# A change to a kernel

A Trainium2 kernel in raw Bass. Each change is traced through the code before it is run; then its result is given, and at the end why.

## The inputs

From the reference program:

~~~python
kernel_name = 'mk_gnn_preln_d2_gnn_r8_5d20ee'
~~~

The reference program's inputs, by name, type and shape:

~~~text
x: float32 [6250, 48]
src: int32 [200000]
dst: int32 [200000]
edge_attr_40: float32 [200000, 40]
edge_weight: float32 [200000]
node_type_119: int32 [6250]
node_vec: float32 [6250]
L0_gnn_Wq: float32 [4, 48, 48]
L0_gnn_gq: float32 [4, 48]
L0_gnn_bq: float32 [4, 48]
L0_gnn_Wk: float32 [4, 48, 48]
L0_gnn_gk: float32 [4, 48]
L0_gnn_bk: float32 [4, 48]
L0_gnn_Wm: float32 [4, 48, 48]
L0_gnn_Wu: float32 [4, 96, 48]
L0_gnn_go: float32 [4, 48]
L0_gnn_bo: float32 [4, 48]
L0_gnn_F1W: float32 [40, 48]
L0_gnn_F1b: float32 [48]
L0_gnn_F2W: float32 [48, 48]
L0_gnn_F2b: float32 [48]
L0_gnn_gn: float32 [48]
L0_gnn_bn: float32 [48]
L0_gnn_emb: float32 [119, 32]
L0_gnn_adapt: float32 [32, 32]
~~~

## The kernel

This version passes the check below. Parts that the changes do not touch are left out, as marked.

~~~python
from contextlib import ExitStack
import concourse.bass as bass
from concourse import mybir
F32, BF16, F16, FP8 = mybir.dt.float32, mybir.dt.bfloat16, mybir.dt.float16, mybir.dt.float8e4
I32, I16 = mybir.dt.int32, mybir.dt.int16
ALU, ACT, AX = mybir.AluOpType, mybir.ActivationFunctionType, mybir.AxisListType
ds = bass.ds
N, E, H, RBF, L, G, NELEM = 6250, 200000, 48, 40, 4, 32, 119
CUT, KSTEP, ALPHA = 6.0, 5, 0.8
P = 128
NB = -(-N // P)
TAIL = N - (NB - 1) * P
NPAD = NB * P
CAP = P
EP = 125
# ... lines 16 to 21 left out
NS = 8
HG = 16
SC = ET // NS
# ... lines 25 to 47 left out
def build(nc, x, src, dst, edge_attr_40, edge_weight, node_type_119, node_vec, Wq, gq, bq, Wk, gk, bk, Wm, Wu, go,
# ... lines 49 to 51 left out
    SOURCES = nc.dram_tensor("edge_source_blocks", (2, SC, NS // 2 * EP), BF16)
# ... lines 53 to 64 left out
    with ctx:
# ... lines 66 to 70 left out
        s_hot, s_bst = sem("first_place_hots"), sem("first_place_sources_marked")
        s_found, s_looked = sem("place_cells_counted_bases_found"), sem("place_bases_looked_up_and_step_before_done")
        s_kept, s_keys = sem("rows_in_dram"), [sem(f"key_rows_loaded_{k}") for k in range(2)]
        s_srcrows = [sem(f"source_rows_loaded_{k}") for k in range(2)]
# ... lines 75 to 78 left out
        s_init, s_ends, s_clear = sem("weights_loaded"), sem("edge_ends_loaded"), sem("grid_cleared")
# ... lines 80 to 149 left out
        s_hots = [[sem(f"hots_loaded_{p}_{i}") for i in range(3)] for p in range(2)]
        s_slots = [sem(f"slots_loaded_{p}") for p in range(2)]
        def scope():
            return ExitStack()
        def sb(stack, name, shape, dt=F32):
            return stack.enter_context(nc.sbuf_tensor(name, shape, dt))
        X = sb(ctx, "X", [P, NB, H])
        HA = sb(ctx, "HA", [P, NB, DW])
        HN, ACC = HA[:, :, 0:H], HA[:, :, H:DW]
        SMAX = sb(ctx, "SMAX", [P, NB])
        DEG = sb(ctx, "DEG", [P, NB])
        MULT = sb(ctx, "MULT", [P, NB])
        LOGM = sb(ctx, "LOGM", [P, NB])
        STAT = sb(ctx, "STAT", [P, 4, NB])
        iota_f = sb(ctx, "iota_f", [P, P])
        iota_i = sb(ctx, "iota_i", [P, P], I32)
        part_f = sb(ctx, "part_f", [P, 1])
        part_i = sb(ctx, "part_i", [P, 1], I32)
        ident = sb(ctx, "ident", [P, P])
        ident8 = sb(ctx, "ident8", [P, P], FP8)
        ones8 = sb(ctx, "ones8", [P, 1], FP8)
        ones_row = sb(ctx, "ones_row", [1, P])
        half_pi = sb(ctx, "half_pi", [P, 1])
        zero1 = sb(ctx, "zero1", [P, 1])
        small_var = sb(ctx, "small_var", [P, 1])
        LP = sb(ctx, "LP", [P, 6, L, H])
        GN = sb(ctx, "GN", [P, 2, H])
        WQK = sb(ctx, "WQK", [H, L, 2 * H])
        WM = sb(ctx, "WM", [H, L, H])
        WU2 = sb(ctx, "WU2", [H, L, H])
        WUF = sb(ctx, "WUF", [2 * H, L, H])
        n_extra = sb(ctx, "n_extra", [1, 1], I32)
        n_all = sb(ctx, "n_all", [1, 1], I32)
        extra_f = sb(ctx, "extra_f", [P, 1])
        ones16 = sb(ctx, "ones16", [P, 1], BF16)
        ones_f = sb(ctx, "ones_f", [P, 1])
        psum = ctx.enter_context(nc.psum_tensor("psum", [P, 8 * 512], F32))
        def bank(b, n=1):
            return psum[:, b * 512:(b + n) * 512]
        first = ctx.enter_context(scope())
        GT = sb(first, "GT", [P, 3, NB, FW], BF16)
        with first, scope() as st:
            rec_space = sb(st, "rec_space", [P, 4 * NS * 2 * RW])
            rec_rings = rec_space[:, :].rearrange("p (r s j w) -> p r s j w", r=4, s=NS, j=2)
            rec_out = rec_rings[0:EP]
            W1 = rec_space[:, 0:NB * FW].rearrange("p (b w) -> p b w", w=FW)
            zeros = sb(st, "zeros", [P, NB * RW // 3])
            kind_of = sb(st, "kind_of", [P, NB], I32)
            ends = rec_out[:, :, :, :, :].rearrange("p r s j w -> p (r s j w)")[:, 0:3 * ET].bitcast(I32).rearrange("p (k t) -> p k t", k=3)
            src_i, dst_i, tmp_i = (ends[:, k] for k in range(3))
            length = tmp_i.bitcast(F32)
            fields = sb(st, "fields", [EP, ET, 5])
            key_f = sb(st, "key_f", [EP, ET])
            ident_16, ident_h = sb(st, "ident_16", [EP, EP], BF16), sb(st, "ident_h", [EP, EP], F16)
            key_rows = sb(st, "key_rows", [EP, 2, KC * NS * EP], F16)
            key_16, keys_t = key_rows[:, 0, 0:ET], key_rows[0:SC // 2, 1, 0:2 * NS * EP].rearrange("p (c e) -> p c e", c=2)
            F1 = sb(st, "F1", [P, P])
            F1B = sb(st, "F1B", [P, 1])
            F2 = sb(st, "F2", [P, 2 * H])
            home = sb(st, "home", [EP, 3, NS])
            less_block = sb(st, "less_block", [P, 1])
            hist_space = sb(st, "hist_space", [P, NS * NB])
            hist = hist_space[0:NB, :].rearrange("p (s b) -> p s b", s=NS)
            base = sb(st, "base", [P, 4, 2, 2, NB])
            next_base = zeros[:, 0:16 * NB].rearrange("p (q s a b) -> p q s a b", q=4, s=2, a=2)
            bases = (base, next_base)
            source_rows = zeros[:, 16 * NB:16 * NB + 4 * EP].bitcast(BF16).rearrange("p (r e) -> p r e", r=2)
            src_t = key_rows[0:SC // 2, 0, 0:4 * NS // 2 * EP].bitcast(BF16).rearrange("p (c h e) -> p c h e", c=2, h=2)
            cell = sb(st, "cell", [NB, 6, NB])
            cell_i = sb(st, "cell_i", [NB, 2, NB], I32)
            hot_bs, hot_bd = sb(st, "hot_bs", [EP, 2, NB, HG], BF16), sb(st, "hot_bd", [EP, 2, NB, HG], BF16)
            one_bs = hot_bs[:, :, :, :].rearrange("p r b j -> p (r b j)")[:, 0:3 * NS * 64].rearrange("p (r s b) -> p r s b", r=3, s=NS)
            one_bd = hot_bd[:, :, :, :].rearrange("p r b j -> p (r b j)")[:, 0:3 * NS * NB].rearrange("p (r s b) -> p r s b", r=3, s=NS)
            bs_16, bd_16 = sb(st, "bs_16", [EP, ET], BF16), sb(st, "bd_16", [EP, ET], BF16)
            iota_space = sb(st, "iota_space", [P, NB * HG], BF16)
# ... lines 225 to 230 stand in the diff
            junk = sb(st, "junk", [EP, NS * EP], BF16)
            earlier = junk[0:NB, :].bitcast(F32)[:, 0:NS * NB].rearrange("p (s b) -> p s b", s=NS)
            look = sb(st, "look", [EP, NS, 2, NB])
            flat_look = look[:, :, :, :].rearrange("p s a b -> p (s a b)")
            EMB, embT, adapt_sb = flat_look[0:NELEM, 0:2 * G], flat_look[0:G, P:P + NELEM], flat_look[0:G, 2 * P:2 * P + G]
            kind_f, mult_f = flat_look[0:NB, 3 * P:4 * P], flat_look[0:NB, 4 * P:5 * P]
            kind_i = flat_look[0:NB, 5 * P:6 * P].bitcast(I32)
            found = sb(st, "found", [EP, NS, 2])
            rank = sb(st, "rank", [EP, 2, NS])
            slot_a, slot_b, slot_m = (sb(st, n, [EP, NS]) for n in ("slot_a", "slot_b", "slot_m"))
            slot_all = sb(st, "slot_all", [P, SR, NS], I32)
            slot_i = slot_all[0:EP, :, :]
            attr_in = sb(st, "attr_in", [EP, 2, NS, JB, RBF])
            attr_t = sb(st, "attr_t", [P, 2, 4 * EP])
            act_t = sb(st, "act_t", [P, 2, 4 * EP])
        with scope() as st:
            TT = sb(st, "TT", [P, 3, NB, TW], BF16)
            TS, TD = TT[:, :, :, 0:KW], TT[:, :, :, KW:TW]
            with scope() as s2:
                pair_t = sb(s2, "pair_t", [2 * H, 2, GC * P])
                node_t = sb(s2, "node_t", [H, 2, GC * P])
                Z = sb(s2, "Z", [P, NB, H])
                z_sq = sb(s2, "z_sq", [P, 2, GC, H])
                qk_sq = sb(s2, "qk_sq", [P, 2, GC, 2, H])
                qk = sb(s2, "qk", [P, GC, 2, H])
                WT = sb(s2, "WT", [P, NB, TW])
                z_stat = sb(s2, "z_stat", [P, 4, NB])
                qk_stat = sb(s2, "qk_stat", [P, 3, 2 * NB])
            with scope() as s2:
                rec = sb(s2, "rec", [P, 1, RW])
                td_row = sb(s2, "td_row", [P, 3, DW], BF16)
                ts_row = sb(s2, "ts_row", [P, 3, KW], BF16)
                oh = sb(s2, "oh", [P, NG, 3, GC, P], FP8)
                oh_d = sb(s2, "oh_d", [P, GC, P], FP8)
                os32 = sb(s2, "os32", [P, GC, P])
                src_e = sb(s2, "src_e", [P, GC, G])
                gate = sb(s2, "gate", [P, GC, H])
                cw = sb(s2, "cw", [P, 3, GC])
                val = sb(s2, "val", [P, GC, KW])
                xk = sb(s2, "xk", [P, GC, KW])
                runmax = sb(s2, "runmax", [P, P])
                rowmax = sb(s2, "rowmax", [P, 4])
                smax3 = sb(s2, "smax3", [P, 3], BF16)
                S1 = sb(s2, "S1", [P, 1])
                ES = sb(s2, "ES", [P, 2, 1])
                V1 = sb(s2, "V1", [P, 1, KW])
                pick = sb(s2, "pick", [1, 5], I32)
                copied = sb(s2, "copied", [P, RW])
            with scope() as s2:
                recs_g = sb(s2, "recs_g", [P, 2, NB, RW])
                hots = sb(s2, "hots", [P, NG, 3, GC, P], FP8)
                hots_dst = sb(s2, "hots_dst", [P, NG, GC, P], FP8)
                adjs = sb(s2, "adjs", [P, NG, GC, P], FP8)
                att = sb(s2, "att", [P, NG, GC, XW])
                table_g = sb(s2, "table_g", [P, 2, 3, G], BF16)
                src_g = sb(s2, "src_g", [P, GC, G])
                pairs = sb(s2, "pairs", [P, GC, G])
                pair_sum = sb(s2, "pair_sum", [P, 2, GC])
                gates = sb(s2, "gates", [P, GC, KW])
                vals_g = sb(s2, "vals_g", [P, 4, GC, 3, KW])
                sum_g = sb(s2, "sum_g", [P, KW])
                before = sb(s2, "before", [P, P], FP8)
                less_own = sb(s2, "less_own", [P, 1])
                pair_up8 = sb(s2, "pair_up8", [P, P // 2])
                pack = sb(s2, "pack", [P, P // 2 + 1], BF16)
                degrees = sb(s2, "degrees", [P, NB, NB], BF16)
                same = sb(s2, "same", [P, 2, GC, P], FP8)
                counted = sb(s2, "counted", [P, NB])
                repeated = sb(s2, "repeated", [P, 2, NB])
                slots_g = sb(s2, "slots_g", [P, 2, NB, KS], BF16)
                crowded = sb(s2, "crowded", [P, NB, NB], BF16)
            with scope() as s2:
                carry_h = sb(s2, "carry_h", [P, 2, NB, KW])
                vals = sb(s2, "vals", [P, NB, 3, KW])
                xks = sb(s2, "xks", [P, 2, GC, KW])
# ... lines 306 to 345 left out
        def program(name, e):
# ... lines 347 to 353 left out
            def barrier(without=()):
                for who in ENGINES:
                    if who in without:
                        continue
                    if who == name:
                        e.wait_ge(order, count[0])
                        e.drain().then_inc(order, 1)
# ... lines 361 to 404 left out
            def bc(ap, shape):
                return ap.broadcast_to(shape)
# ... lines 407 to 433 left out
            def load_all():
                serial([
# ... lines 436 to 444 left out
                    po(lambda e: e.iota(slot_all[:, :, :].rearrange("p r s -> p (r s)"), pattern=[[1, SR * NS]], base=SPILL - EP * SR * NS,
                                        channel_multiplier=SR * NS)),
                ])
                if name == "sync":
# ... lines 449 to 452 left out
                    for b in range(NB):
                        e.dma_start(rec_rows[b].rearrange("p (g w) -> p g w", g=3), zeros[:, :].unsqueeze(1).broadcast_to([P, 3, NB * RW // 3])).then_inc(s_clear, 16)
                    e.dma_start(rec_over[ZERO], zeros[:, 0:RW]).then_inc(s_clear, 16)
# ... lines 456 to 462 left out
                steps = [
                    po(lambda e: e.iota(iota_i[:, :], pattern=[[1, P]], base=1, channel_multiplier=0)),
                    po(lambda e: e.iota(part_i[:, :], pattern=[[0, 1]], base=0, channel_multiplier=1)),
# ... lines 466 to 532 left out
            def combine_weights():
# ... lines 534 to 537 left out
                serial([
# ... lines 539 to 545 left out
                    v(lambda e: e.tensor_tensor(wqk, wqk, STAT[0:H, 0, 0:2 * L].unsqueeze(2).broadcast_to([H, 2 * L, H]), ALU.subtract)),
                ])
            def mark_fields():
                if name == "vector":
                    e.wait_ge(s_ends, 16 * 3)
                serial([
                    v(lambda e: e.scalar_tensor_tensor(key_f[:, :], length, -1.0, length, ALU.mult, ALU.max)),
                    v(lambda e: e.tensor_scalar(key_f[:, :], key_f[:, :], CUT, None, ALU.min)),
                    a(lambda e: e.activation(key_f[:, :], key_f[:, :], ACT.Sin, bias=half_pi[0:EP, 0:1], scale=-2 * HALF_PI / CUT)),
# ... lines 555 to 566 left out
                serial([
# ... lines 568 to 572 left out
                    v(lambda e: e.tensor_scalar(less_block[:, :], part_f[:, :], 64.0, 64.0, ALU.is_ge, ALU.mult)),
                    v(lambda e: e.tensor_tensor(less_block[:, :], less_block[:, :], part_f[:, :], ALU.subtract)),
# ... lines 575 to 582 left out
                if name == "scalar":
# ... lines 584 to 587 left out
                    last.then_inc(s_kept, 1)
                    e.wait_ge(s_kept, 1)
                    for c in range(2):
                        e.dma_start(KEYS[c * SC // 2:(c + 1) * SC // 2, :], keys_t[:, c, :]).then_inc(s_kept, 16)
# ... lines 592 to 598 left out
            def count_cells():
# ... lines 600 to 608 left out
                if name == "vector":
# ... lines 610 to 612 left out
                    e.tensor_copy(iota_16[:, :, :], iota_f[0:EP, 0:NB].unsqueeze(2).broadcast_to([EP, NB, HG])).then_inc(s_hdve, 1)
                    e.wait_ge(s_hdve, 2)
                    for g in range(groups):
# ... lines 616 to 618 left out
                        e.tensor_tensor(hot_bs[:, g % 2], iota_16[:, :, :], bs_16[:, c0:c0 + HG].unsqueeze(1).broadcast_to([EP, NB, HG]), ALU.is_equal)
                        e.tensor_tensor(hot_bd[:, g % 2], iota_16[:, :, :], bd_16[:, c0:c0 + HG].unsqueeze(1).broadcast_to([EP, NB, HG]), ALU.is_equal).then_inc(s_hdve, 1)
# ... lines 621 to 625 left out
                if name == "scalar":
                    load_edges(0)
                    e.wait_ge(s_kept, 33)
# ... lines 629 to 632 left out
                    last.then_inc(s_kept, 1)
                    e.wait_ge(s_kept, 34)
                    for c in range(2):
                        e.dma_start(SOURCES[:, c * SC // 2:(c + 1) * SC // 2, :].rearrange("h i e -> i h e"), src_t[:, c, :, :]).then_inc(s_kept, 16)
                if name == "tensor":
# ... lines 638 to 645 left out
                    e.wait_ge(s_kept, 1)
# ... lines 647 to 653 left out
                steps = [
# ... lines 655 to 670 left out
                    v(lambda e: e.memset(base[:, :, :, :, :], 0.0)),
# ... lines 672 to 675 left out
                for s in range(2):
                    rows = slice(64 * s, 64 * s + NB)
                    steps.append(v(lambda e, s=s, rows=rows: e.tensor_copy(base[rows, :, s, 0, :], earlier[:, s::2, :])))
                    steps.append(v(lambda e, s=s, rows=rows: e.tensor_copy(base[rows, :, s, 1, :], before.unsqueeze(1).broadcast_to([NB, 4, NB]))))
# ... lines 680 to 695 left out
            def mlp_half(h):
                pair, s0 = h // 2, 4 * (h % 2)
                streams = slice(s0, s0 + 4)
                batch, j0 = 2 * pair // JB, 2 * pair % JB
                out_of = lambda lo, hi: rec_out[:, pair % 4, streams, :, lo:hi]
                attr_of = lambda s: attr_in[:, batch % 2, s, j0:j0 + 2, :]
                def out_free():
                    if pair >= 4:
                        scattered(2 * pair - 8)
                        scattered(2 * pair - 7)
                out_ps = bank(7 if h % 2 else 2)[0:EP, 0:8 * H]
                def flip():
                    e.wait_ge(s_edges[batch % 2], 16 * (batch // 2 + 1))
                    if h:
                        e.wait_ge(m_in, taken_at["take", h - 1])
                    for n in range(4):
                        last = e.transpose(bank(5)[0:2 * RBF, n * EP:(n + 1) * EP], attr_of(s0 + n).rearrange("p j r -> p (j r)"), ident[0:EP, 0:EP])
                    told(last, m_hid, hidden_at, ("flip", h))
                def take():
                    e.wait_ge(m_hid, hidden_at["flip", h])
                    if h >= 2:
                        e.wait_ge(m_hid, hidden_at["hide", h - 2])
                    told(e.copy(attr_t[0:2 * RBF, h % 2, :], bank(5)[0:2 * RBF, 0:4 * EP]), m_in, taken_at, ("take", h))
                def hide():
                    e.wait_ge(m_in, taken_at["take", h])
                    if h:
                        e.wait_ge(m_act, activated_at["activate", h - 1])
                    told(e.matmul(bank(6)[:, 0:4 * EP], F1[:, :], attr_t[:, h % 2, :], start=True, stop=True), m_hid, hidden_at, ("hide", h))
                def activate():
                    e.wait_ge(m_hid, hidden_at["hide", h])
                    if h >= 2:
                        e.wait_ge(m_out, multiplied_at["multiply", h - 2])
                    told(e.activation(act_t[0:64 + H, h % 2, :], bank(6)[0:64 + H, 0:4 * EP], ACT.Silu, bias=F1B[0:64 + H, 0:1]), m_act, activated_at, ("activate", h))
                def multiply():
                    e.wait_ge(m_act, activated_at["activate", h])
                    if 2 <= h < READY:
                        e.wait_ge(s_gated, h - 1)
                    for n in range(4):
                        last = e.matmul(out_ps[:, n * 2 * H:(n + 1) * 2 * H], act_t[:, h % 2, n * EP:(n + 1) * EP], F2[:, :], start=True, stop=True)
                    told(last, m_out, multiplied_at, ("multiply", h))
                def cut_off():
                    e.wait_ge(m_out, multiplied_at["multiply", h])
                    out_free()
                    last = e.tensor_tensor(out_of(F_GATE, F_GATE + H), out_ps.rearrange("p (s j w) -> p s j w", s=4, j=2),
                                           fields_s[:, streams, 2 * pair:2 * pair + 2, 2:3].broadcast_to([EP, 4, 2, H]), ALU.mult)
                    if h < READY:
                        last.then_inc(s_gated, 1)
                def assemble():
                    out_free()
                    e.copy(out_of(0, RBF), attr_in[:, batch % 2, streams, j0:j0 + 2, :])
                    told(e.copy(out_of(F_SRC, RW), fields_s[:, streams, 2 * pair:2 * pair + 2, :]), m_act, activated_at, ("assemble", h))
                return dict(flip=flip, take=take, hide=hide, activate=activate, multiply=multiply, cut_off=cut_off, assemble=assemble)
            def mlp_step(h, stage, first=0):
                if first <= h < ITER:
                    mlp_half(h)[stage]()
            def first_records():
                if name in ("tensor", "scalar", "vector"):
                    e.wait_ge(order, count[0])
                    e.wait_ge(s_init, 16 * LOADS)
                if name == "tensor":
                    e.wait_ge(s_kept, 34)
                for h in range(READY + 2):
                    if name == "tensor":
                        for stage, back in (("flip", 0), ("hide", 1), ("multiply", 2)):
                            if 0 <= h - back < READY:
                                mlp_step(h - back, stage)
                    if name == "scalar":
                        for stage, back in (("take", 0), ("activate", 1), ("assemble", 2)):
                            if 0 <= h - back < READY:
                                mlp_step(h - back, stage)
                    if name == "vector" and 0 <= h - 2 < READY:
                        mlp_step(h - 2, "cut_off")
            def place_edges():
                by_stream = lambda arr: arr[:, :].rearrange("p (s i) -> p s i", s=NS)
                found_ps = bank(0, 2)
                hist_ps = bank(3)[:, 0:8 * NB].rearrange("p (q s b) -> p q s b", q=4, s=2)
                mask = bank(4)[0:EP, 0:EP]
                pair_of = lambda hots, i, q: hots[:, i % 3, 2 * q:2 * q + 2, :].rearrange("p s b -> p (s b)")
                def load_keys(c):
# ... lines 775 to 789 stand in the diff
                    load_keys(1)
                if name == "sync":
                    load_edges(1)
                    for c in range(ITER // KC):
                        if c >= 1:
                            for i in range(c * KC, (c + 1) * KC):
                                load_sources(i)
                        if c >= 2:
                            load_keys(c)
                        if c % 4 == 3 and (c + 5) // 4 < ITER // JB:
                            load_edges((c + 5) // 4)
                if name == "tensor":
                    def count(i):
                        if i == 0:
                            e.wait_ge(s_hot, 1)
                        else:
                            e.wait_ge(s_looked, i)
                        for q in range(4):
                            e.matmul(hist_ps[:, q, :, :].rearrange("p s b -> p (s b)"), pair_of(one_bs, i, q), pair_of(one_bd, i, q), start=True, stop=True)
                    def find_bases(i):
                        if i < 2:
                            e.wait_ge(s_bst, 2 * i + 2)
                        else:
                            e.wait_ge(m_in, taken_at["mark", i])
                        for q in range(4):
                            o = (q // 2) * 512 + (q % 2) * 4 * NB
                            last = e.matmul(found_ps[0:EP, o:o + 4 * NB], one_bsT[:, i % 2, q * EP:(q + 1) * EP], bases[i % 2][:, q, :, :, :].rearrange("p s a b -> p (s a b)"),
                                            start=True, stop=True)
                        last.then_inc(s_found, 1)
                    count(0)
                    find_bases(0)
                    for i in range(ITER):
                        if i + 1 < ITER:
                            count(i + 1)
                            find_bases(i + 1)
                        mlp_step(i + LEAD + 1, "flip", READY)
                        mlp_step(i + LEAD, "hide", READY)
                        mlp_step(i + LEAD - 1, "multiply", READY)
                if name == "scalar":
                    def near_sources(i):
                        e.wait_ge(s_srcrows[i % 2], 16 * (i // 2 + 1))
                        if i in (2, 3):
# ... lines 832 to 846 stand in the diff
                            told(near_sources(i + 2), m_act, activated_at, ("near", i + 2))
                        mlp_step(i + LEAD - 1, "activate", READY)
                        mlp_step(i + LEAD - 2, "assemble", READY)
                        if i + 2 < ITER:
                            e.wait_ge(m_act, activated_at["near", i + 2])
                            told(mark_sources(i + 2), m_in, taken_at, ("mark", i + 2))
                if name == "vector":
                    iota49 = iota_f[0:EP, 0:NB].unsqueeze(1).broadcast_to([EP, NS, NB])
                    def make_hots(i):
                        if i >= 3:
                            e.wait_ge(s_found, i - 2)
                        bsv = by_stream(bs_16)[:, :, i:i + 1].broadcast_to([EP, NS, NB])
                        bdv = by_stream(bd_16)[:, :, i:i + 1].broadcast_to([EP, NS, NB])
                        e.scalar_tensor_tensor(home[:, i % 3, :], by_stream(bs_16)[:, :, i], float(NB * P), by_stream(bd_16)[:, :, i], ALU.mult, ALU.add)
                        e.tensor_tensor(one_bs[:, i % 3, :, 0:NB], iota49, bsv, ALU.is_equal)
                        last = e.tensor_tensor(one_bd[:, i % 3], iota49, bdv, ALU.is_equal)
                        if i == 0:
                            last.then_inc(s_hot, 1)
                    def rank_stream(i, s):
                        if s == 0 and i % KC == 0:
                            e.wait_ge(s_keys[i // KC % 2], 16 * (i // KC // 2 + 1))
                        o = (i % KC) * NS * EP + s * EP
                        e.scalar_tensor_tensor(junk[:, s * EP:(s + 1) * EP], key_rows[:, i // KC % 2, o:o + EP], key_f[:, s * SC + i:s * SC + i + 1], mask,
                                                      ALU.is_equal, ALU.mult, accum_out=rank[:, i % 2, s:s + 1])
                    e.tensor_copy(mask, lower[:, :])
                    make_hots(0)
                    make_hots(1)
                    make_hots(2)
                    def move_on(i):
# ... lines 876 to 886 stand in the diff
                    for i in range(ITER):
                        e.wait_ge(s_found, i + 1)
                        e.drain()
# ... lines 890 to 896 stand in the diff
                                if i + 1 < ITER:
                                    rank_stream(i + 1, s)
                            more[0] += n
                        rank_more(2)
                        e.drain()
                        e.tensor_reduce(found[:, :, :], look[:, :, :, :], AX.X, ALU.add)
                        rank_more(2)
                        e.drain()
                        e.tensor_tensor(slot_m[:, :], rank[:, i % 2, :], found[:, :, 0], ALU.add)
                        rank_more(1)
                        e.drain()
                        e.scalar_tensor_tensor(slot_a[:, :], slot_m[:, :], float(NB), home[:, i % 3, :], ALU.mult, ALU.add)
                        e.scalar_tensor_tensor(slot_b[:, :], slot_m[:, :], float(1 - NB), found[:, :, 1], ALU.mult, ALU.add)
                        rank_more(1)
                        e.drain()
                        e.scalar_tensor_tensor(slot_b[:, :], slot_m[:, :], float(CAP), slot_b[:, :], ALU.is_ge, ALU.mult)
                        rank_more(2)
                        if i >= SR:
# ... lines 915 to 920 stand in the diff
                            make_hots(i + 3)
                        mlp_step(i + LEAD - 2, "cut_off", READY)
                if name == "gpsimd":
                    e.wait_ge(s_clear, 16 * (NB + 1))
                    for i in range(ITER):
                        e.wait_ge(s_idx, i + 1)
                        if i % 2 == 0:
                            e.wait_ge(m_act, activated_at["assemble", i + 1])
                        if i >= 4:
                            scattered(i - 4)
                        for s in range(NS):
                            e.indirect_dma_start(REC[:, :], bass.IndirectOffsetOnAxis(ap=slot_all[:, i % SR, s:s + 1], axis=0),
                                                 rec_rings[:, (i // 2) % 4, s, i % 2, :], None).then_inc(s_scat[i % 4], 16)
                    for i in range(ITER - 4, ITER):
                        scattered(i)
                barrier()
                serial([v(lambda e: e.tensor_scalar(iota_f[:, :], iota_f[:, :], 1.0, None, ALU.add))])
            def wide(ap, w=H):
                return ap.unsqueeze(2).broadcast_to([P, NB, w])
            def every(ap, w=H):
                return ap.unsqueeze(1).broadcast_to([P, NB, w])
            def normalise(to, of, tmp, g=None, b=None):
                mean, var = STAT[:, 0, :], STAT[:, 1, :]
                steps = [
                    v(lambda e: e.tensor_reduce(mean, of, AX.X, ALU.add)),
                    v(lambda e: e.tensor_scalar(mean, mean, 1.0 / H, None, ALU.mult)),
                    v(lambda e: e.tensor_tensor(to, of, wide(mean), ALU.subtract)),
                    v(lambda e: e.tensor_tensor(tmp, to, to, ALU.mult)),
                    v(lambda e: e.tensor_reduce(var, tmp, AX.X, ALU.add)),
                    v(lambda e: e.tensor_scalar(var, var, 1.0 / H, 1e-5, ALU.mult, ALU.add)),
                    a(lambda e: e.activation(mean, var, ACT.Sqrt)),
                    v(lambda e: e.reciprocal(var, mean)),
                    v(lambda e: e.tensor_tensor(to, to, wide(var), ALU.mult)),
                ]
                if g is not None:
                    steps += [v(lambda e: e.tensor_tensor(to, to, every(g), ALU.mult)),
                              v(lambda e: e.tensor_tensor(to, to, every(b), ALU.add))]
                return steps
            def first_table_steps():
                of, part = W1[:, :, :], lambda k: GT[:, k, :, :]
                return [
                    *normalise(HN[:, :, :], X[:, :, :], W1[:, :, 0:H]),
                    v(lambda e: e.tensor_scalar(HN[:, :, :], HN[:, :, :], 0.0, None, ALU.max)),
                    v(lambda e: e.tensor_scalar(LOGM[:, :], MULT[:, :], 1.0, None, ALU.max)),
                    a(lambda e: e.activation(LOGM[:, :], LOGM[:, :], ACT.Ln)),
                    v(lambda e: e.tensor_tensor(W1[:, :, 0:H], HN[:, :, :], wide(MULT[:, :]), ALU.mult)),
                    v(lambda e: e.tensor_copy(W1[:, :, H:KW], MULT[:, :].unsqueeze(2))),
                    a(lambda e: e.copy(part(0), of)),
                    v(lambda e: e.memset(ACC[:, :, :], 0.0)),
                    v(lambda e: e.tensor_tensor(of, of, part(0), ALU.subtract)),
                    a(lambda e: e.copy(part(1), of)),
                    v(lambda e: e.tensor_tensor(part(2), of, part(1), ALU.subtract)),
                ]
            folds, mixes, tables, links = [0], [0], [0], [0]
            def layer_nodes(done, ahead):
                tile = lambda t: slice(t * GC, (t + 1) * GC)
                some = lambda ap: ap.unsqueeze(2).broadcast_to([P, GC, H])
                each = lambda ap: ap.unsqueeze(1).broadcast_to([P, GC, H])
                both = lambda ap: ap.rearrange("p (c k) -> p c k", k=2).unsqueeze(3).broadcast_to([P, GC, 2, H])
                each_both = lambda ap: ap.unsqueeze(1).broadcast_to([P, GC, 2, H])
                gains_qk, shifts_qk, gain, shift = (bank(7)[:, lo * H:hi * H] for lo, hi in ((0, 2), (2, 4), (4, 5), (5, 6)))
                gains_qk, shifts_qk = (ap.rearrange("p (k h) -> p k h", k=2) for ap in (gains_qk, shifts_qk))
                pairs_flipped = bank(0, 2)[0:2 * H, 0:GC * P]
                mixed = bank(2)[:, 0:GC * H].rearrange("p (c h) -> p c h", h=H)
                nodes_flipped = bank(3, 2)[0:H, 0:GC * P]
                projected = bank(5, 2)[:, 0:GC * P].rearrange("p (c w) -> p c w", w=P)[:, :, 0:2 * H]
                qk_view = projected.rearrange("p c (k h) -> p c k h", k=2)
                gain_in, shift_in = (GN[:, 0, :], GN[:, 1, :]) if done is None else (LP[:, 4, done, :], LP[:, 5, done, :])
                f0, m0, q0 = NG * folds[0], NG * mixes[0], NG * tables[0]
                mixing, tabling = done is not None, ahead is not None
                qk_cols = lambda t: slice(t * 2 * GC, (t + 1) * 2 * GC)
                def stages(plan):
                    for step in range(-1, NG + 4):
                        for lag, fn in plan:
                            if 0 <= step - lag < NG:
# ... lines 996 to 1002 left out
                if name == "tensor":
                    def spin(spot):
                        e.matmul(spot[:, 0:2 * P], ident8[:, :], ident[:, :].bitcast(BF16), start=True, stop=True)
                        for _ in range(SPINS - 1):
                            multiply_again(spot[:, 0:2 * P], ident8[:, :], ident[:, :].bitcast(BF16), start=True, stop=True)
# ... lines 1008 to 1097 left out
                if name == "scalar":
# ... lines 1099 to 1113 left out
                    def deviation(t):
                        e.wait_ge(n_var, f0 + t + 1)
                        e.activation(z_stat[:, 2, tile(t)], z_stat[:, 1, tile(t)], ACT.Sqrt, bias=small_var[:, 0:1], scale=1.0 / H).then_inc(n_dev, 1)
# ... lines 1117 to 1128 left out
                    def qk_deviation(t):
                        if tabling:
                            e.wait_ge(q_var, q0 + t + 1)
                            e.activation(qk_stat[:, 1, qk_cols(t)], qk_stat[:, 0, qk_cols(t)], ACT.Sqrt, bias=small_var[:, 0:1], scale=1.0 / H).then_inc(q_dev, 1)
# ... lines 1133 to 1148 left out
                if name == "gpsimd":
# ... lines 1150 to 1163 left out
                    if tabling:
                        e.memset(WT[:, :, H:KW], 1.0)
                        e.memset(SMAX[:, :], -BIG)
                        e.tensor_copy(WT[:, :, KW + H:2 * KW], LOGM[:, :].unsqueeze(2)).then_inc(n_fill, 1)
# ... lines 1168 to 1174 left out
            def build_one_hots(n, ohg):
                spots = bank(0, 2)
                where = lambda f: rec[:, 0:n, f:f + 1].broadcast_to([P, n, P])
                iotas = iota_f[:, :].unsqueeze(1).broadcast_to([P, n, P])
# ... lines 1179 to 1185 left out
            def gather(n, spot, hot, rows, width):
                return t(many([lambda e, c=c, k=k: e.matmul(spot(c), hot[:, c, :], rows(c, k)[:, 0:width], start=k == 0, stop=k == 2)
# ... lines 1188 to 1198 left out
            def scatter(n, hots, vals, spot):
                return t(many([lambda e, c=c: e.matmul(spot, hots[:, c, :], vals[:, c, :], start=c == 0, stop=c == n - 1) for c in range(n)]))
# ... lines 1201 to 1204 left out
            def gate_values(n, ohg, bs, bd):
                return [
# ... lines 1207 to 1212 left out
                    v(lambda e: e.tensor_tensor(gate[:, 0:n, :], rec[:, 0:n, F_GATE:F_GATE + H], cw[:, 0, 0:n].unsqueeze(2).broadcast_to([P, n, H]), ALU.add)),
# ... lines 1214 to 1217 left out
                    v(lambda e: e.tensor_tensor(ACC[:, ds(bs, 1), :], ACC[:, ds(bs, 1), :], bank(6)[:, 0:KW].unsqueeze(1), ALU.add)),
# ... lines 1219 to 1236 left out
            def extra_chunks(body, held, most, take=plain_chunk):
                barrier()
                n = extra_count(held, most)
                with e.If(n > 0):
                    with e.Fori(0, n) as j:
# ... lines 1242 to 1244 left out
                        in_turn([(who, lambda e: e.drain(), 1) for who in ENGINES])
# ... lines 1246 to 1248 left out
            def gate_row(b, p, now=True, then=True):
# ... lines 1250 to 1270 left out
                each_cell = iota_p.unsqueeze(1).broadcast_to([P, GC, P])
# ... lines 1272 to 1361 left out
                if name == "vector":
                    def make_hot_src(k):
# ... lines 1364 to 1366 left out
                        e.tensor_tensor(hots[:, of(k), 2, :, :], each_cell,
                                        recs_g[:, par(k), cols(k), F_SRC:F_SRC + 1].broadcast_to([P, GC, P]), ALU.is_equal, saturate=False).then_inc(hot_src.sem, 1)
                    def make_hot_dst(k):
                        until(adj_made, k - NG)
                        e.tensor_tensor(hots_dst[:, of(k), :, :], each_cell,
                                        recs_g[:, par(k), cols(k), F_DST:F_DST + 1].broadcast_to([P, GC, P]), ALU.is_equal, saturate=False).then_inc(hot_dst.sem, 1)
# ... lines 1373 to 1390 left out
                    slot = iota_p[:, 0:KS].unsqueeze(1).broadcast_to([P, NB, KS])
                    def mark_filled(k):
                        if of(k) == NG - 1:
                            until_row(ranks_taken, k)
                            of_row(slots_stored, 16, back=2)
                            e.tensor_tensor(slots_g[:, 0], slot, counted[:, :].unsqueeze(2).broadcast_to([P, NB, KS]), ALU.is_equal).then_inc(slots_begun.sem, 1)
                    def mark_empty(k):
                        if of(k) == NG - 1:
                            until_row(slots_begun, k)
                            until(src_taken, k)
                            e.tensor_scalar(crowded[:, sl(b - 1), :], repeated[:, par(k), :].unsqueeze(1), float(KS), None, ALU.is_gt)
                            e.tensor_tensor(slots_g[:, 1], slot, repeated[:, par(k), :].unsqueeze(2).broadcast_to([P, NB, KS]), ALU.is_gt).then_inc(slots_told.sem, 1)
# ... lines 1403 to 1408 left out
                    def keep_row(k):
                        if of(k) == NG - 1:
                            until_row(row_added, k)
                            e.tensor_tensor(ACC[:, sl(b - 1), :], ACC[:, sl(b - 1), :], sum_g[:, :].unsqueeze(1), ALU.add)
                    stages([(4, make_values), (3, pair_up), (0, make_hot_src), (5, add_row), (2, take_ranks), (0, make_hot_dst), (5, keep_row), (3, mark_filled), (4, mark_empty)])
                if name == "scalar":
# ... lines 1415 to 1430 left out
                    def take_same(k):
                        until(same_made, k)
                        until(ranked, k - 2)
                        e.activation(same[:, buf(k), :, :], cells(wide_b), ACT.Relu, bias=less_own[:, 0:1], saturate=False).then_inc(same_taken.sem, 1)
# ... lines 1435 to 1444 left out
                if name == "gpsimd":
# ... lines 1446 to 1449 left out
                    def add_pairs(k):
                        until(pair_cut, k)
                        until(nodes_taken, k - 1)
                        e.tensor_tensor(gates[:, :, 0:H], recs_g[:, par(k), cols(k), F_GATE:F_GATE + H],
                                        pair_sum[:, 1, :].unsqueeze(2).broadcast_to([P, GC, H]), ALU.add).then_inc(gate_made.sem, 1)
# ... lines 1455 to 1490 left out
            def list_extra():
                barrier()
                is_bad, before, spot, spare = (bad[:, k] for k in range(4))
                spot_i, hi_i, lo_i = (bad_i[:, k] for k in range(3))
                place, early, to, of = (list_f[:, k] for k in range(4))
                at = lambda ap, n: ap.unsqueeze(2).broadcast_to([NB, NB, n])
                count_to = lambda n: iota_f[0:NB, 0:n].unsqueeze(1).broadcast_to([NB, NB, n])
                serial([
# ... lines 1499 to 1507 left out
                    v(lambda e: e.tensor_scalar(spot, before, bank(1)[0:NB, 0:1], extra_f[0:NB, 0:1], ALU.add, ALU.add)),
                    v(lambda e: e.tensor_tensor(spot, spot, is_bad, ALU.mult)),
                    v(lambda e: e.tensor_scalar(spot_i, spot, 1.0, None, ALU.subtract)),
# ... lines 1511 to 1522 left out
                    v(lambda e: e.tensor_scalar(place, part_f[:, 0:1].broadcast_to([P, 32]), 32.0, None, ALU.mult)),
# ... lines 1524 to 1547 left out
            def running_max(n, hots, score):
                return [a(lambda e: e.activation(os32[:, 0:n, :], hots[:, 0:n, :], ACT.Copy, bias=-BIG, scale=BIG))] + [
# ... lines 1550 to 1574 left out
            def extra_sum(bs, bd):
                return [stage_src(bs), stage_dst(bd), *build_one_hots(1, oh[:, 0]), *scores(1, oh[:, 0], bs, bd, S1[:, 0:1]),
# ... lines 1577 to 1581 left out
                        v(lambda e: e.tensor_tensor(ACC[:, ds(bs, 1), :], ACC[:, ds(bs, 1), :], bank(7)[:, 0:KW].unsqueeze(1), ALU.add))]
            half = (range(0, 3), range(3, NG))
            triple = (range(0, 3), range(3, 6), range(6, 7))
            def attention_row(b, p, rows=range(4), ahead=True):
# ... lines 1586 to 1805 left out
                if name == "gpsimd":
# ... lines 1807 to 1810 left out
                    def place(i, back=0):
# ... lines 1812 to 1819 left out
                        e.tensor_tensor(placed_s[:, trio(i), :, :], slots[:, w, 0, trio(i), :].unsqueeze(3).broadcast_to([P, n, KS, 3]),
                                        score_high[:, w, trio(i), :].unsqueeze(2).broadcast_to([P, n, KS, 3]), ALU.mult).then_inc(placed.sem, 1)
# ... lines 1822 to 1845 left out
                    def keep_row(back):
                        if back in rows:
                            e.wait_ge(added.sem, nth(added, 1, back))
                            e.tensor_tensor(ACC[:, sl(b - back), :], ACC[:, sl(b - back), :], row_sum[:, :].unsqueeze(1), ALU.add).then_inc(row_kept.sem, 1)
# ... lines 1850 to 1922 left out
            def spread_extra(bs, bd):
                hot = lambda to, f: v(lambda e: e.tensor_tensor(to[:, :], iota_f[:, :], rec_l[:, f:f + 1].broadcast_to([P, P]), ALU.is_equal))
                return [
# ... lines 1926 to 1933 left out
                    v(lambda e: e.tensor_tensor(g_x[:, ds(bd, 1), :], g_x[:, ds(bd, 1), :], bank(5)[:, 0:H].unsqueeze(1), ALU.add)),
                ]
            def spread_extra_chunks():
                barrier()
                n = extra_count(n_all, NX)
                with e.If(n > 0):
                    with e.Fori(0, n) as j:
# ... lines 1941 to 1945 left out
                        in_turn([(who, lambda e: e.drain(), 1) for who in ENGINES])
# ... lines 1947 to 1949 left out
            def spread_step(k):
                spread_extra_chunks()
                now, then = k % 2, (k + 1) % 2
                for g in range(NG):
# ... lines 1954 to 1956 left out
                    some = lambda ap: ap.unsqueeze(2).broadcast_to([P, GC, H])
# ... lines 1958 to 2044 left out
~~~

## The check

Each version is built for the chip and then run in the instruction-level simulator with its race detector on. The run must end, and the outputs must be finite and agree with the reference within bounds. A version can fail by a data race, a semaphore race, a deadlock, NaN or inf, wrong values, a read of memory that it has not written, or a refusal by the build. The simulator fills memory that was never written with NaN and refuses most reads of bytes that still belong to an earlier tile.

## Change 1, to the kernel above

~~~diff
--- before.py
+++ after.py
@@ -225,6 +225,7 @@
             iota_16 = iota_space[0:EP, :].rearrange("p (b j) -> p b j", j=HG)
             nears = (iota_space[:, 0:4 * EP], hist_space[:, 0:2 * EP].bitcast(BF16))
             one_bsT = sb(st, "one_bsT", [P, 2, 4 * EP])
+            first_rows = one_bsT[:, 1, :].bitcast(BF16).rearrange("p (r e) -> p r e", r=2)
             lower = sb(st, "lower", [EP, EP], F16)
             upper = sb(st, "upper", [NB, NB])
             ones49 = sb(st, "ones49", [NB, P])
@@ -775,15 +776,19 @@
                     if c >= 2:
                         e.wait_ge(s_looked, KC * (c - 1))
                     e.dma_start(key_rows[:, c % 2, :], KEYS[c * KC:(c + 1) * KC, :].rearrange("i e -> (i e)").partition_broadcast(EP)).then_inc(s_keys[c % 2], 16)
+                def rows_of(i):
+                    return (first_rows if i < 2 else source_rows)[:, i % 2, :]
                 def load_sources(i):
+                    if i == 2:
+                        e.wait_ge(s_kept, 66)
+                        e.wait_ge(s_clear, 16 * (NB + 1))
                     if i in (2, 3):
                         e.wait_ge(s_bst, 2 * (i - 2) + 1)
                     if i >= 4:
                         e.wait_ge(m_act, activated_at["near", i - 2])
-                    e.dma_start(source_rows[:, i % 2, :], SOURCES[:, i, :].unsqueeze(1).broadcast_to([2, 64, 4 * EP])).then_inc(s_srcrows[i % 2], 16)
+                    e.dma_start(rows_of(i), SOURCES[:, i, :].unsqueeze(1).broadcast_to([2, 64, 4 * EP])).then_inc(s_srcrows[i % 2], 16)
                 if name == "scalar":
                     e.wait_ge(s_kept, 66)
-                    e.wait_ge(s_clear, 16 * (NB + 1))
                     load_sources(0)
                     load_sources(1)
                     load_keys(0)
@@ -832,15 +837,17 @@
                             e.wait_ge(s_bst, 2 * (i - 2) + 2)
                         if i >= 4:
                             e.wait_ge(m_in, taken_at["mark", i - 2])
-                        return e.activation(nears[i % 2], source_rows[:, i % 2, :], ACT.Abs, bias=less_block[:, 0:1])
+                        return e.activation(nears[i % 2], rows_of(i), ACT.Abs, bias=less_block[:, 0:1])
                     def mark_sources(i):
                         if i >= 2:
                             e.wait_ge(s_found, i - 1)
                         return e.activation(one_bsT[:, i % 2, :], nears[i % 2], ACT.Relu, bias=ones_f[:, 0:1], scale=-1.0)
-                    for i in range(2):
-                        near_sources(i).then_inc(s_bst, 1)
-                        e.wait_ge(s_bst, 2 * i + 1)
-                        mark_sources(i).then_inc(s_bst, 1)
+                    near_sources(0).then_inc(s_bst, 1)
+                    e.wait_ge(s_bst, 1)
+                    mark_sources(0).then_inc(s_bst, 1)
+                    near_sources(1).then_inc(s_bst, 1)
+                    e.wait_ge(s_bst, 3)
+                    mark_sources(1).then_inc(s_bst, 1)
                     for i in range(ITER):
                         mlp_step(i + LEAD, "take", READY)
                         if i + 2 < ITER:
@@ -876,11 +883,8 @@
                         e.wait_ge(s_found, i + 1)
                         for s in range(2):
                             spot = lambda r: bases[r % 2][64 * s:64 * s + NB, :, s, 0, :]
-                            e.tensor_tensor(spot(i + 1), spot(i), hist_ps[64 * s:64 * s + NB, :, s, :], ALU.add)
-                    e.wait_ge(s_clear, 16 * (NB + 1))
-                    for s in range(2):
-                        e.tensor_copy(next_base[64 * s:64 * s + NB, :, s, 1, :], base[64 * s:64 * s + NB, :, s, 1, :])
-                    move_on(0)
+                            last = e.tensor_tensor(spot(i + 1), spot(i), hist_ps[64 * s:64 * s + NB, :, s, :], ALU.add)
+                        return last
                     e.drain()
                     for s in range(NS):
                         rank_stream(0, s)
@@ -890,7 +894,8 @@
                         for h in range(2):
                             last = e.tensor_tensor(look[:, 4 * h:4 * h + 4, :, :], found_ps[0:EP, h * 512:h * 512 + 8 * NB].rearrange("p (s a b) -> p s a b", s=4, a=2),
                                                    one_bd[:, i % 3, 4 * h:4 * h + 4, :].unsqueeze(2).broadcast_to([EP, 4, 2, NB]), ALU.mult)
-                        last.then_inc(s_looked, 1)
+                        if i:
+                            last.then_inc(s_looked, 1)
                         more = [0]
                         def rank_more(n):
                             for s in range(more[0], more[0] + n):
@@ -915,6 +920,11 @@
                             scattered(i - SR)
                         e.drain()
                         e.tensor_tensor(slot_i[:, i % SR, :], slot_a[:, :], slot_b[:, :], ALU.add).then_inc(s_idx, 1)
+                        if i == 0:
+                            e.wait_ge(s_clear, 16 * (NB + 1))
+                            for s in range(2):
+                                e.tensor_copy(next_base[64 * s:64 * s + NB, :, s, 1, :], base[64 * s:64 * s + NB, :, s, 1, :])
+                            move_on(0).then_inc(s_looked, 1)
                         if i + 1 < ITER - 1:
                             move_on(i + 1)
                         if i + 3 < ITER:
~~~

### Trace

1. Hunks in order.
- Names `first_rows`, a bf16 view of `one_bsT[:, 1, :]`.
- `rows_of(i)` sends sources 0 and 1 to `first_rows`; later ones stay in `source_rows` (inside `zeros`). The `s_clear` wait leaves the scalar queue, and `load_sources(2)` on sync gains `s_kept` 66 and `s_clear`.
- `near_sources` reads `rows_of(i)`; the two-trip marking loop is unrolled.
- `move_on` returns its last add. The `s_clear` wait, the copies into `next_base[..., 1, :]` and `move_on(0)` leave the front of the vector loop.
- `look` at i = 0 no longer increments `s_looked`.
- The copies and `move_on(0)` reappear after the `slot_i` add at i = 0, carrying `s_looked` 1.

2. Shape of the new view. `one_bsT` is F32 [P, 2, 4*EP], so `[:, 1, :]` is 500 words, or 1000 bf16, split by `r=2` into two rows of 500. The old `source_rows` had 4*EP words, giving the same [P, 2, 500]. The DMA destination `rows_of(i)` is [128, 500] as before, fed from `broadcast_to([2, 64, 4 * EP])`, so all 128 partitions are written before `ACT.Abs` reads. The slice starts 2000 bytes in, a multiple of 2. No new storage is allocated.

3. Does `first_rows` collide with the marks written over it? Queue order on scalar: `near_sources(0)` reads row 0 and increments `s_bst` to 1. After that wait, `mark_sources(0)` writes `one_bsT[:, 0]`, disjoint from both rows, and brings 2. `near_sources(1)` reads row 1 and brings 3. `e.wait_ge(s_bst, 3)` then stands before `mark_sources(1)`, which overwrites `one_bsT[:, 1]`, hence both rows. Row 0's reader had finished at value 1, row 1's at value 3. Both loads had landed before their readers, through `s_srcrows[0]` and `s_srcrows[1]` at 16. The unrolled order equals the old loop, and that order is what protects the alias.

4. Readers of `one_bsT`. `find_bases(0)` waits `s_bst` 2 and reads half 0; `find_bases(1)` waits `s_bst` 4, which follows `mark_sources(1)`. So raw source rows never reach the matmul. `mark_sources(3)`, the next writer of half 1, waits `s_found` 2, after `find_bases(1)`.

5. Could the early load meet an older use of scratch? The scalar loads come in `place_edges`, after `first_records`, where scalar waits `order` at `count[0]`, and after `s_kept` 66. No printed line touches `one_bsT` before them. `nears[1]` lies over `hist_space` and `nears[0]` over `iota_space`; near(0) and near(1) may now run before the clear ends. Their older users sit in `count_cells`, whose serial steps the `order` wait covers; some of those lines are left out.

6. Sources 2 and 3. `key_rows` with `KC * NS * EP` columns must hold `src_t` and `keys_t` of 16*EP, and sync must begin at i = 2, so KC = 2. At c = 1 sync calls `load_sources(2)`. It waits `s_kept` 66 (1 + 32 + 1 + 32, so the `SOURCES` stores have landed) and `s_clear` 16*(NB+1) (the DMAs reading `zeros` are finished), then `s_bst` 1. `load_sources(3)` follows on the same queue behind those waits, plus `s_bst` 3. Semaphore mixing: `s_srcrows[0]` gets its second 16 only after `s_bst` 1, when near(0) has passed its wait for 16; `s_srcrows[1]` likewise after `s_bst` 3. No wait can be met by the wrong load. Trip i = 4 waits `activated_at["near", 2]`, and row 0 of `source_rows` was read by near(2).

7. Key loads on scalar. `load_keys(0)` overwrites `src_t` in `key_rows[:, 0]`; the kept `e.wait_ge(s_kept, 66)` means the stores from it are complete. `load_keys(2)` waits `s_looked` 2. Value 2 comes from `look` at i = 1, and the eight `rank_stream(1, s)` ran in trip 0 (2+2+1+1+2 = 8), earlier on the in-order vector queue.

8. `s_looked` by hand. Trip 0: `look` gives nothing, `move_on(0).then_inc(s_looked, 1)` gives 1. Trip 1: `look` gives 2. Trip i gives i+1, as before. Who waits for 1? `count(1)`, which overwrites bank 3. The `move_on(0)` reads of `hist_ps` must precede it: the increment sits on the second add and the first add is ahead of it in VectorE's FIFO. `find_bases(1)` follows `count(1)`, reads `next_base`, and overwrites banks 0 and 1. The two copies, both adds and the `look(0)` reads are all at or before the increment.

9. Same-engine hazard: `move_on(1)` comes right behind `move_on(0)` and reads `spot(1)`, which was just written, with no drain. The VectorE page of the Trainium skill says its pipeline flush does not make such a read safe. But `move_on(1)` opens with `e.wait_ge(s_found, 2)`. That needs `find_bases(1)`, behind `count(1)`, behind `s_looked` 1, the completion of `move_on(0)`. The chain orders the read. It also orders the read of `hist_ps` for step 1 and the write of `spot(2)` into `base` after `find_bases(0)`.

10. Does that chain close into a cycle? For `s_looked` 1, vector needs `s_found` 1 (`count(0)`, `find_bases(0)`: `s_hot`, `s_bst` 2), the first keys, and `s_clear`. None needs `count(1)` or anything behind it on tensor. At i = 0 no `scattered` call is made, and `cut_off` comes after. Sync's `s_clear` wait depends on stores that sync issued in `load_all`. Scalar's near(2) needs `load_sources(2)`, which needs near(0) only; `load_edges(1)` ahead of it has its body left out but its place is unchanged. Tensor's later flips are only delayed.

11. `next_base` content. The copies fill a = 1 on rows 64s to 64s+NB, the adds fill a = 0; other rows keep the zeros. `s_clear` now stands just before the copies, so the clearing DMAs no longer read those bytes. `source_rows` begins at `16 * NB`, past them. Copies and adds touch different `a`, so their lack of a drain is harmless.

12. Middle and last trips. At i = 5, `move_on(6)` and `look` with `s_looked` 6 are unchanged. At the end, `i + 1 < ITER - 1` still stops the adds. `make_hots(i + 3)` waits `s_found` i+1 as before. `return last` yields the s = 1 add, so `.then_inc` has an instruction to attach to.

13. Weighing. No fault was met. The riskiest new access is `mark_sources(1)` writing over `first_rows`, closed by `e.wait_ge(s_bst, 3)`; next is `move_on(1)` behind `move_on(0)`, closed by its `s_found` wait of 2. The remaining doubt is an earlier use of `one_bsT` in left-out lines. The forecast is a pass.

Verdict before the run: it passes the check (chance of passing: 86 in 100).

### Result

The version passed the check. It also gave the right result on a Trainium2 chip.

## Why change 1 passed

A near version failed with a semaphore race:

~~~text
SemaphoreRace: Activation (I-199573) waits for semaphore $112 source_rows_loaded_0 >= 16, which can be met by Activation (I-199568) (incremented it to 16) and also by SP (I-138) (incremented it to 32): on hardware the wait may pass after either.
~~~

From that version to this one:

~~~diff
--- before.py
+++ after.py
@@ -783,4 +783,6 @@
                         e.wait_ge(s_kept, 66)
                         e.wait_ge(s_clear, 16 * (NB + 1))
+                    if i in (2, 3):
+                        e.wait_ge(s_bst, 2 * (i - 2) + 1)
                     if i >= 4:
                         e.wait_ge(m_act, activated_at["near", i - 2])
@@ -884,4 +886,5 @@
                             last = e.tensor_tensor(spot(i + 1), spot(i), hist_ps[64 * s:64 * s + NB, :, s, :], ALU.add)
                         return last
+                    e.drain()
                     for s in range(NS):
                         rank_stream(0, s)
~~~

The easiest place to break is the wait in `load_sources`. Loads 0 and 1 now land in `first_rows`, and loads 2 and 3 in `source_rows`. `e.wait_ge(s_bst, 2 * (i - 2) + 1)` is therefore no longer needed to protect bytes and looks spare. Yet loads 0 and 2 still share `s_srcrows[0]`: scalar issues load 0, sync issues load 2, and `near_sources(0)` waits for 16. `s_bst` reaches 1 only when `near_sources(0)` has finished, past that wait, so load 2 cannot help meet it; `s_bst` 3 does the same for load 3.

The near version lacks that wait. Its message names `source_rows_loaded_0 >= 16`, met by the Activation load (16) or the SP load (32), which is this pair. The rule that one wait must not be met by either of two unordered increments comes from the message. The DMA page agrees: with two DMAs in flight on one semaphore, the later one's early engine increments can fill the count. The near version on a chip is not run. Its other missing line, `e.drain()` before `rank_stream(0, s)`, is not what the message names.

The new alias holds because `e.wait_ge(s_bst, 3)` precedes `mark_sources(1)`. The delayed `move_on(0)` holds because `count(1)` waits for its `s_looked` 1.

The trace in hindsight. The forecast was right. Step 6 decided the near version's point: it placed the second 16 of `s_srcrows[0]` after `s_bst` 1. Steps 3, 8 and 9 closed the alias and the moved increment.

Step 10 is false in "which needs near(0) only": `load_sources(2)` also waits `s_kept` 66 and `s_clear` 16*(NB+1), as step 6 itself lists. No cycle follows, since the stores behind both are issued earlier.

Step 5 rested on left-out lines of `count_cells` for the older users of the scratch, and step 11 on an unprinted clearing of `zeros`. The pass leaves no reported fault at either place in the simulator; the chip run gave the right result.

To carry over. When a load is moved to a buffer of its own, check whether the wait that guarded the old buffer also keeps two loads on one semaphore apart before treating it as spare.
